# Earlier p5 load and split, earlier GroupNorm factors, and a reordered ScalarE/VectorE hand-over from the convolution phase to the output phase, with a new layout of the buffers that reuse the t1 region

A Trainium2 kernel in raw Bass, reviewed for correctness before it was run.

## The reference

~~~python
import numpy as np
import jax
import jax.numpy as jnp
def _softmax(x, axis=-1):
    return jax.nn.softmax(x, axis=axis)
def _gelu(x):
    return jax.nn.gelu(x, approximate=True)
def _silu(x):
    return jax.nn.silu(x)
def _sigmoid(x):
    return jax.nn.sigmoid(x)
def _layernorm(x, axis=-1, eps=1e-05):
    m = jnp.mean(x, axis=axis, keepdims=True)
    v = jnp.var(x, axis=axis, keepdims=True)
    return (x - m) / jnp.sqrt(v + eps)
def _scatter_add(tgt, idx, src, axis=0):
    return tgt.at[idx].add(src)
def _segment_sum(src, seg, n):
    return jax.ops.segment_sum(src, seg, n)
kernel_name = 'mk_conv_preact_d2_conv_nchw256_r2_78ec61'
def setup_inputs(seed: int=0):
    np.random.seed(seed)
    _w = jnp.asarray
    def _rec_inputs():
        import jax
        import jax.numpy as jnp
        _gk = jax.random.key(seed)
        x = -0.0003929 + 0.9999 * jax.random.normal(jax.random.fold_in(_gk, 1), (16, 128, 32, 32), jnp.float32)
        return x
    x = _rec_inputs()
    def _L0_conv_setup():
        import math
        import jax, jax.numpy as jnp
        from jax import lax
        import numpy as np
        DN = ('NCHW', 'OIHW', 'NCHW')
        key = jax.random.key(seed)
        k0, k1, k2, k3, k4, k5 = jax.random.split(key, 6)
        n, c, h, w = (16, 128, 32, 32)
        x = jax.random.normal(k0, (n, c, h, w), jnp.float32)
        b1 = math.sqrt(3.0 / h)
        p1 = jax.random.uniform(k1, (h, c // 8), jnp.float32, -b1, b1)
        p3 = jax.random.normal(k2, (c, 1, 9, 9), jnp.float32) * 0.05
        p4 = jax.random.normal(k3, (c, 4, 5, 1), jnp.float32) * 0.05
        b5 = math.sqrt(3.0 / (c * w // 8))
        p5 = jax.random.uniform(k4, (c // 8, w, 1, 3 * c), jnp.float32, -b5, b5)
        p6 = jax.random.normal(k5, (c, 1, 1, 3), jnp.float32) * 0.3
        return {'x': x, 'p1': p1, 'p3': p3, 'p4': p4, 'p5': p5, 'p6': p6}
    _L0_conv_all = _L0_conv_setup()
    _L0_conv_in = {k: v for k, v in _L0_conv_all.items() if k in ('p1', 'p3', 'p4', 'p5', 'p6')}
    del _L0_conv_all
    def _L1_conv_setup():
        import jax, jax.numpy as jnp
        import numpy as np
        BN_EPS = 1e-05
        def _haar_details(x):
            B, C, H, W = x.shape
            xb = x.reshape(B, C, H // 2, 2, W // 2, 2)
            p = xb[:, :, :, 0, :, 0]
            q = xb[:, :, :, 0, :, 1]
            r = xb[:, :, :, 1, :, 0]
            s = xb[:, :, :, 1, :, 1]
            cH = (p + q - r - s) * 0.5
            cV = (p - q + r - s) * 0.5
            cD = (p - q - r + s) * 0.5
            return (cH, cV, cD)
        key = jax.random.key(seed)
        k1, k2 = jax.random.split(key)
        B, C, H, W = (8, 128, 64, 64)
        x = jax.random.normal(k1, (B, C, H, W), dtype=jnp.float32)
        conv_w = jax.random.normal(k2, (C, 4 * C), dtype=jnp.float32) * (1.0 / np.sqrt(4 * C))
        gamma = jnp.ones((C,), dtype=jnp.float32)
        beta = jnp.zeros((C,), dtype=jnp.float32)
        return {'x': x, 'conv_w': conv_w, 'gamma': gamma, 'beta': beta}
    _L1_conv_all = _L1_conv_setup()
    _L1_conv_in = {k: v for k, v in _L1_conv_all.items() if k in ('conv_w', 'gamma', 'beta')}
    del _L1_conv_all
    return {'x': x, 'L0_conv_p1': _L0_conv_in['p1'], 'L0_conv_p3': _L0_conv_in['p3'], 'L0_conv_p4': _L0_conv_in['p4'], 'L0_conv_p5': _L0_conv_in['p5'], 'L0_conv_p6': _L0_conv_in['p6'], 'L1_conv_conv_w': _L1_conv_in['conv_w'], 'L1_conv_gamma': _L1_conv_in['gamma'], 'L1_conv_beta': _L1_conv_in['beta']}
def reference(x, L0_conv_p1, L0_conv_p3, L0_conv_p4, L0_conv_p5, L0_conv_p6, L1_conv_conv_w, L1_conv_gamma, L1_conv_beta):
    import jax
    import jax.numpy as jnp
    def _L0_conv_ref(x, p1, p3, p4, p5, p6):
        import math
        import jax, jax.numpy as jnp
        from jax import lax
        import numpy as np
        DN = ('NCHW', 'OIHW', 'NCHW')
        n, c, h, w = x.shape
        t1 = jnp.einsum('nchw,he->ncew', x, p1)
        xp = jnp.pad(x, ((0, 0), (0, 0), (1, 1), (0, 0)))
        t2 = jnp.stack([xp[:, :, k:k + h, :] for k in range(3)], axis=2)
        t3 = lax.conv_general_dilated(t1, p3, (1, 1), ((4, 4), (4, 4)), dimension_numbers=DN, feature_group_count=c)
        t4 = lax.conv_general_dilated(t3, p4, (1, 1), ((2, 2), (0, 0)), dimension_numbers=DN, feature_group_count=c // 4)
        t5 = jnp.einsum('ncew,ewf->ncf', t4, p5[:, :, 0, :])
        t6 = lax.conv_general_dilated(t5[:, :, None, :], p6, (1, 1), ((0, 0), (1, 1)), dimension_numbers=DN, feature_group_count=c)[:, :, 0, :]
        out = jnp.einsum('ncf,nfp->ncp', t6, t2.reshape(n, 3 * c, h * w))
        return (out / math.sqrt(3 * c)).reshape(n, c, h, w)
    def _L1_conv_ref(x, conv_w, gamma, beta):
        import jax, jax.numpy as jnp
        import numpy as np
        BN_EPS = 1e-05
        def _haar_details(x):
            B, C, H, W = x.shape
            xb = x.reshape(B, C, H // 2, 2, W // 2, 2)
            p = xb[:, :, :, 0, :, 0]
            q = xb[:, :, :, 0, :, 1]
            r = xb[:, :, :, 1, :, 0]
            s = xb[:, :, :, 1, :, 1]
            cH = (p + q - r - s) * 0.5
            cV = (p - q + r - s) * 0.5
            cD = (p - q - r + s) * 0.5
            return (cH, cV, cD)
        B, C, H, W = x.shape
        xs = jax.lax.stop_gradient(x)
        cH, cV, cD = _haar_details(xs)
        up = lambda t: jax.image.resize(t, (B, C, H, W), method='bilinear')
        enhanced = jnp.concatenate([x, up(cH), up(cV), up(cD)], axis=1)
        y = jnp.einsum('bchw,oc->bohw', enhanced, conv_w)
        mean = jnp.mean(y, axis=(0, 2, 3), keepdims=True)
        var = jnp.mean((y - mean) ** 2, axis=(0, 2, 3), keepdims=True)
        y_hat = (y - mean) * jax.lax.rsqrt(var + BN_EPS)
        out = jax.nn.relu(y_hat * gamma[None, :, None, None] + beta[None, :, None, None])
        return out
    def _gn(v, G=32, eps=1e-05):
        B_, C_, H_, W_ = v.shape
        g = v.reshape(B_, G, C_ // G, H_, W_)
        m = jnp.mean(g, axis=(2, 3, 4), keepdims=True)
        s = jnp.var(g, axis=(2, 3, 4), keepdims=True)
        return ((g - m) / jnp.sqrt(s + eps)).reshape(v.shape)
    def _ln_c(v, eps=1e-06):
        m = jnp.mean(v, axis=1, keepdims=True)
        s = jnp.var(v, axis=1, keepdims=True)
        return (v - m) / jnp.sqrt(s + eps)
    def _ln_t(v, eps=1e-05):
        m = jnp.mean(v, axis=-1, keepdims=True)
        s = jnp.var(v, axis=-1, keepdims=True)
        return (v - m) / jnp.sqrt(s + eps)
    def _to_tokens(v):
        B_, C_, H_, W_ = v.shape
        return v.reshape(B_, C_, H_ * W_).transpose(0, 2, 1)
    def _from_tokens(t, like):
        B_, C_, H_, W_ = like.shape
        return t.transpose(0, 2, 1).reshape(B_, C_, H_, W_)
    x = x + _L0_conv_ref(_gn(x), L0_conv_p1, L0_conv_p3, L0_conv_p4, L0_conv_p5, L0_conv_p6)
    x = x + _L1_conv_ref(_gn(x), L1_conv_conv_w, L1_conv_gamma, L1_conv_beta)
    return x
_drawn_inputs = setup_inputs
def setup_inputs(seed=0):
    import zlib
    import numpy as np
    out = dict(_drawn_inputs(seed))
    spreads = {'L1_conv_gamma': (1.0, 0.2), 'L1_conv_beta': (0.0, 0.1)}
    factors = {}
    for name, (base, spread) in spreads.items():
        noise = np.random.default_rng([zlib.crc32(name.encode()), seed]).standard_normal(out[name].shape)
        drawn = base * np.exp(spread * noise) if base else spread * noise
        out[name] = jnp.asarray(drawn.astype(out[name].dtype))
    for name, factor in factors.items():
        out[name] = (out[name] * factor).astype(out[name].dtype)
    return out
~~~

## The kernel before

This version passed the check below.

Parts that the change does not touch are left out, as marked.

~~~python
import concourse.bass as bass
from concourse import mybir
from contextlib import ExitStack
F32 = mybir.dt.float32
F32R = mybir.dt.float32r
ALU = mybir.AluOpType
ACT = mybir.ActivationFunctionType
N, C, H, W = 16, 128, 32, 32
HW = H * W
CI = 4
G = C // CI
E = 16
KD, KX, K4 = 9, 9, 5
NF = 3 * C
J = W // 2
JP = J + 2
NO = N + 1
TAPS, MID = 5, 2
TAP_ORDER = (2, 0, 1, 3, 4)
R, B = 8, 4
RS = 5
RESIDENT = 12
D_ORDER = (0, 1, 2, 3, 5, 4, 6, 7)
D_AT = {3: (0,), 4: (1,), 5: (2,), 6: (3, 5), 7: (4, 6)}
BY_SP = 6
TR, DR = 3, 3
JC, JL = 4, 4
GN_EPS = 1e-5
BN_EPS = 1e-5
HALF = HW // 2
ZP = J + 2
WARM, WARM_LAST = 3, 3
PIECES = [(0, slice(0, HALF)), (0, slice(HALF, HW))] + [(n, slice(0, HW)) for n in range(1, N)]
STORES = [(0, 1), (1, 2), (2, 3), (3, 4), (4, 5)] + [(n, min(n + 2, N + 1)) for n in range(5, N + 1, 2)]
TCOLS, MCOLS = CI * TAPS * 2 * E, B * C
ACT_STATS = {4: 0, 7: 1, 10: 2, 13: 3}
BY_ACT = len(ACT_STATS)
EARLY, PER_QUAD = 8, 4
AGGR_AT, ST1_AT, GST_AT = 4, 4, 6
P5_AT = 7
def build(nc, x, p1_blk_in, taps_in, mix_in, p5_in, p6, w_in, gamma, beta, out):
    ctx = ExitStack()
    with ctx:
        def sem(name):
            return ctx.enter_context(nc.semaphore(name))
        base = -(-nc.sbuf_base // 32) * 32
        whole = ctx.enter_context(nc.sbuf_tensor("whole", [128, (nc.sbuf_top - base) // 4 - 8], F32))
        cursor = [base]
        def put(name, shape, dtype=F32):
            t = nc.alloc_sbuf_tensor_at(name, [128] + list(shape), dtype, offset=cursor[0])
            n = 4
            for k in shape:
                n *= k
            cursor[0] += -(-n // 32) * 32
            return t
        ident = put("ident", [128])
        g_mean = put("g_mean", [G, CI])
        p6_sb = put("p6_sb", [3])
        a6 = put("a6", [3, N])
        gb = put("gb", [2])
        sty = put("sty", [N, 12])
# ... lines 62 to 64 left out
        mv1 = put("mv1", [N, 2])
        gs1 = put("gs1", [N, 2])
        rs1 = put("rs1", [3, N])
        st2 = put("st2", [2, 12])
        mv2 = put("mv2", [2, 2])
        gs2 = put("gs2", [2, 2])
        rs2 = put("rs2", [2, 5])
        fin = put("fin", [8])
        minus_half = put("minus_half", [1])
        x_sb = put("x_sb", [N, HW])
        region_t = cursor[0]
        t1_all = put("t1_all", [G * JP + 2, NO])
        t1 = t1_all[:, 0:G * JP, :].rearrange("p (g j) n -> p g j n", j=JP)
        end_t = cursor[0]
        one_quad = CI * JP * NO * 4
        def free_behind(last):
            assert cursor[0] <= region_t + last * one_quad
        cursor[0] = region_t
        d_st = put("d_st", [DR, CI, B, JC * NO])
        free_behind(3)
        at_p5 = cursor[0]
        p5_raw = put("p5_raw", [JC, NF])
        at_w = cursor[0]
        w_raw = put("w_raw", [4, C])
        w_det = put("w_det", [4, C])
        free_behind(5)
        p5_hi = put("p5_hi", [JC, NF], F32R)
        free_behind(7)
        p5_lo = put("p5_lo", [JC, NF], F32R)
        w_f = put("w_f", [5, C])
        zp = put("zp", [J, ZP])
        assert cursor[0] <= end_t
        cursor[0] = at_p5
        w_hi = put("w_hi", [5, C], F32R)
        w_lo = put("w_lo", [5, C], F32R)
        assert cursor[0] <= at_w
        cursor[0] = at_w
        u_sb = put("u_sb", [2, NF])
        cursor[0] = region_t
        g1_hi = put("g1_hi", [(H + 2) * W], F32R)
        g1_lo = put("g1_lo", [(H + 2) * W], F32R)
        t6_hi = put("t6_hi", [3, C], F32R)
        t6_lo = put("t6_lo", [3, C], F32R)
        assert cursor[0] <= at_p5
        cursor[0] = region_t - (N - RESIDENT) * HW * 4
        t4_sb = put("t4_sb", [2, JL, B, JC * NO])
        taps_third = put("taps_third", [TCOLS])
        mix_third = put("mix_third", [MCOLS])
        assert cursor[0] <= region_t
        cursor[0] = end_t
        d_split = put("d_split", [NO, 2, JC, C], F32R)
        end_d = cursor[0]
        cursor[0] = end_t
        y_sb = put("y_sb", [N, HW])
        z3 = put("z3", [2, J, J])
        q6 = put("q6", [NF])
        assert cursor[0] <= end_d
        cursor[0] = end_t
        xa = put("xa", [2, W, G])
        p1_blk = put("p1_blk", [2, C])
        ones_row = put("ones_row", [G])
        x_junk = put("x_junk", [HW])
        assert cursor[0] <= end_d
        cursor[0] = end_d
        taps = put("taps", [2, TCOLS])
        mix = put("mix", [2, MCOLS])
        t3_sb = put("t3_sb", [2, B, J * NO])
        taps_in_turn = [taps[:, 0, :], taps[:, 1, :], taps_third[:, :]]
        mix_in_turn = [mix[:, 0, :], mix[:, 1, :], mix_third[:, :]]
        assert cursor[0] <= nc.sbuf_top
        cursor[0] = end_d
        g2_hi = put("g2_hi", [HW], F32R)
        g2_lo = put("g2_lo", [HW], F32R)
        g1_first = put("g1_first", [HW])
        y_junk = g1_first
        zh = put("zh", [2, ZP, W])
        assert cursor[0] <= nc.sbuf_top
        low = ctx.enter_context(nc.psum_tensor("low", [128, 2048], F32))
        high = ctx.enter_context(nc.psum_tensor("high", [128, 2048], F32))
# ... lines 144 to 150 left out
        ps_o, ps_y = wide
        names = ("const ones pads w_raw p5_raw p6_in p1_in xa x_used act_stats t1_mm t1_hi "
                 "w_det w_f w_hi w_lo conv t3_ev d_mm t4_ev d_hi d_lo p5_hi p5_lo u_part "
                 "st1 gst_mm gst_v gst gst_q rs1 t5 u_act u t6_mm t6_hi t6_lo g1_f g1_hi g1_lo o_half o_mm x1 "
                 "st2 st2_mm st2_v st2_e st2_r g2_hi g2_f g2_lo z_mm z_ev zh y_mm y_rd y y_sums "
                 "fin_s fin_q fin relu res dve pool stored").split()
# ... lines 157 to 162 left out
        def chained(eng, name):
            count = [0]
            def link(ins):
                count[0] += 1
                ins.then_inc(s[name], 1)
                eng.wait_ge(s[name], count[0])
            return link
        def columns_apart(v):
            return v.rearrange("p (r j b) -> p r b j", j=J, b=2)
# ... lines 172 to 181 left out
        def d_views(r, some):
# ... lines 183 to 185 left out
            pair = isinstance(some, slice)
            if r < RS:
                form = "p c b (j n) -> p b c j n" if pair else "p c (j n) -> p c j n"
                src = d_st[:, r % DR, :, some, :].rearrange(form, j=JC)
            else:
                form = "p b (c j n) -> p b c j n" if pair else "p (c j n) -> p c j n"
                src = (ps_d if r < R - 1 else ps_t3)[:, some, 0:J * NO].rearrange(form, c=CI, j=JC)
            return src, pick(0), pick(1)
        def mixed(r, h):
            return r + 1 if r < RS else RS + 2 * (r - RS) + h + 1
        blocks = [(jl, co) for jl in range(JL) for co in range(CI)]
        def shuffle(eng, r, some, done):
            eng.wait_ge(s["t4_ev"], r + 1)
            if r >= DR:
                eng.wait_ge(s["d_lo"], B * (r - DR + 1))
            for jl, co in some:
                eng.dma_start(d_st[32 * jl:32 * jl + 32, r % DR, co].rearrange("p b k -> p (b k)"),
# ... lines 203 to 211 left out
        def _(sp):
            def load_taps(r):
                sp.dma_start(taps_in_turn[r % TR], taps_in[r]).then_inc(taps_sem[r % TR], 16)
            def load_mix(r):
                sp.dma_start(mix_in_turn[r % TR], mix_in[r]).then_inc(mix_sem[r % TR], 16)
            load_x(sp, 0)
            sp.dma_start(p1_blk[:, :, :], p1_blk_in).then_inc(s["p1_in"], 16)
            for n in range(2, N, 2):
                load_x(sp, n)
                if n == N - 4:
                    load_taps(0)
            load_mix(0)
            load_taps(1)
            load_mix(1)
            sp.dma_start(p6_sb[:, :], p6.rearrange("c a b d -> c (a b d)")).then_inc(s["p6_in"], 16)
            sp.dma_start(gb[:, 0:1], gamma.rearrange("(c a) -> c a", a=1),
                         allow_slow_non_contiguous=True).then_inc(s["p6_in"], 16)
            sp.dma_start(gb[:, 1:2], beta.rearrange("(c a) -> c a", a=1),
                         allow_slow_non_contiguous=True).then_inc(s["p6_in"], 16)
            sp.wait_ge(s["x_used"], 2 * (N - RESIDENT))
            sp.wait_ge(s["t1_mm"], NO)
            load_taps(2)
            load_mix(2)
            for r in range(TR, R):
                sp.wait_ge(s["conv"], r - 2)
                load_taps(r)
                sp.wait_ge(s["d_mm"], mixed(r - TR, 1))
                load_mix(r)
                shuffle(sp, r - TR, blocks[:BY_SP], d_in)
                if r == R - 1:
                    sp.dma_start(p5_raw[:, :, :], p5_in).then_inc(s["p5_raw"], 16)
                    sp.dma_start(w_raw[:, :, :], w_in).then_inc(s["w_raw"], 16)
            for r in range(RS):
                shuffled(sp, r)
            sp.wait_ge(s["conv"], R)
            sp.wait_ge(s["d_mm"], mixed(R - 1, 1))
            for n in range(RESIDENT, N):
                load_x(sp, n)
            for first, end in STORES:
                sp.wait_ge(s["res"], end)
                n, rows = PIECES[first]
                if first < 2:
                    dst, src = out[n].rearrange("c h w -> c (h w)")[:, rows], x_sb[:, n, rows]
                else:
                    dst = out[n:n + end - first].rearrange("n c h w -> c n (h w)")
                    src = x_sb[:, n:n + end - first, :]
                sp.dma_start(dst, src).then_inc(s["stored"], 16)
            sp.wait_ge(s["stored"], 16 * len(STORES))
        @block.gpsimd
        def _(pool):
            link = chained(pool, "pool")
            pool.memset(ones_row[:, :], 1.0).then_inc(s["ones"], 1)
            pool.memset(t1_all[:, G * JP:G * JP + 2, :], 0.0)
            pool.memset(t1[:, :, 0:2, :].rearrange("p g j n -> p g (j n)"), 0.0).then_inc(s["pads"], 1)
            pool.memset(ident[:, :], 0.0)
            pool.memset(minus_half[:, :], -0.5)
            link(pool.memset(g_mean[:, :, :], 1.0 / CI))
            pool.affine_select(out=ident[:, :], in_=ident[:, :], compare_op=ALU.not_equal, fill=1.0,
                               base=0, pattern=[[-1, 128]], channel_multiplier=1).then_inc(s["const"], 1)
            link(pool.affine_select(out=g_mean[:, :, :], in_=g_mean[:, :, :], compare_op=ALU.is_ge, fill=0.0,
                                    base=0, pattern=[[-CI, G], [0, CI]], channel_multiplier=1))
            pool.affine_select(out=g_mean[:, :, :], in_=g_mean[:, :, :], compare_op=ALU.is_ge, fill=0.0,
                               base=CI - 1, pattern=[[CI, G], [0, CI]], channel_multiplier=-1
                               ).then_inc(s["const"], 1)
            def w_forms():
                pool.wait_ge(s["w_det"], 1)
                w1, w2, w3, minus_w1 = (w_det[:, k, :] for k in range(4))
                pool.tensor_tensor(w_f[:, 1, :], w2, w3, ALU.add)
                link(pool.tensor_tensor(w_f[:, 3, :], w2, w3, ALU.subtract))
                pool.tensor_tensor(w_f[:, 2, :], w1, w_f[:, 1, :], ALU.subtract)
                link(pool.tensor_tensor(w_f[:, 4, :], minus_w1, w_f[:, 3, :], ALU.subtract))
                pool.tensor_tensor(w_f[:, 1, :], w1, w_f[:, 1, :], ALU.add)
                pool.tensor_tensor(w_f[:, 3, :], minus_w1, w_f[:, 3, :], ALU.add).then_inc(s["w_f"], 1)
            for r in range(RS):
                shuffle(pool, r, blocks[BY_SP:], d_in_pool)
            pool.wait_ge(s["conv"], R)
            for jc in range(JC):
                pool.wait_ge(s["p5_hi"], jc + 1)
                pool.tensor_tensor(p5_lo[:, jc, :], p5_raw[:, jc, :], p5_hi[:, jc, :].bitcast(F32),
                                   ALU.subtract).then_inc(s["p5_lo"], 1)
            w_forms()
            pool.wait_ge(s["gst"], 1)
            pool.tensor_tensor(rs1[:, 1, :], rs1[:, 0, :], minus_half[:, :].broadcast_to([128, N]),
                               ALU.pow).then_inc(s["gst_q"], 1)
            def g1_low(n):
                pool.wait_ge(s["g1_hi"], n + 1)
                pool.tensor_tensor(g1_lo[:, W:W + HW], y_sb[:, n, :], g1_hi[:, W:W + HW].bitcast(F32),
                                   ALU.subtract).then_inc(s["g1_lo"], 1)
            def norm_factors(n):
                b = n % 2
                mean, var, rstd, bias = gs2[:, b, 0:1], *(rs2[:, b, i:i + 1] for i in (1, 3, 4))
                pool.wait_ge(s["st2_e"], n + 1)
                link(pool.tensor_tensor(rstd, var, minus_half[:, :], ALU.pow))
                pool.tensor_scalar(bias, mean, -1.0, rstd, ALU.mult, ALU.mult).then_inc(s["st2_r"], 1)
            def z_columns(n):
                pool.wait_ge(s["z_ev"], n + 1)
                if n >= 2:
                    pool.wait_ge(s["y"], 2 * (n - 1))
                rows = zh[:, n % 2, 1:J + 1, :].rearrange("p i (b j) -> p i b j", b=2)
                pool.tensor_tensor(rows[:, :, 0, :], z3[:, n % 2], zp[:, :, 0:J], ALU.add)
                link(pool.tensor_tensor(rows[:, :, 1, :], z3[:, n % 2], zp[:, :, 2:ZP], ALU.add))
                pool.tensor_copy(zh[:, n % 2, 0:ZP:ZP - 1, :],
                                 zh[:, n % 2, 1:J + 1:J - 1, :]).then_inc(s["zh"], 1)
            def g2_low(n):
                pool.wait_ge(s["g2_f"], n + 1)
                pool.tensor_tensor(g2_lo[:, :], y_sb[:, n, :], g2_hi[:, :].bitcast(F32),
                                   ALU.subtract).then_inc(s["g2_lo"], 1)
            pool.wait_ge(s["w_hi"], 1)
            pool.tensor_tensor(w_lo[:, :, :], w_f[:, :, :], w_hi[:, :, :].bitcast(F32),
                               ALU.subtract).then_inc(s["w_lo"], 1)
            for t in range(N + 2):
# ... lines 323 to 330 left out
            pool.wait_ge(s["fin_s"], 1)
            pool.tensor_tensor(fin[:, 4:5], fin[:, 2:3], minus_half[:, :], ALU.pow).then_inc(s["fin_q"], 1)
        @block.scalar
        def _(act):
            for n in range(1, N, 2):
                load_x(act, n)
            def t1_copy(i):
                ps = ps_t1[i % 4]
                ps = ps.rearrange("p (j g) -> p j g", g=G) if i else ps[:, 0:G].unsqueeze(1).broadcast_to([128, J, G])
                act.wait_ge(s["t1_mm"], i + 1)
                act.copy(t1[:, :, 2:2 + J, (i - 1) % NO].rearrange("p g j -> p j g"), ps).then_inc(s["t1_hi"], 1)
            def x_moments(n):
                act.wait_ge(x_in[n], 16)
# ... lines 344 to 352 left out
            def t4_copy(r):
# ... lines 354 to 356 left out
                if r >= 2:
                    shuffled(act, r - 2)
                act.copy(t4_sb[:, r % 2, :, :, :],
                         ps_d[:, :, 0:J * NO].rearrange("p b (l k) -> p l b k", l=JL)).then_inc(s["t4_ev"], 1)
            def d_high(r):
                if r < RS:
                    shuffled(act, r)
                if r == 0:
                    act.wait_ge(s["act_stats"], 2 * BY_ACT)
                for h in range(2):
                    if r >= RS:
                        act.wait_ge(s["d_mm"], mixed(r, h))
                    src, hi, _ = d_views(r, slice(2 * h, 2 * h + 2))
                    act.copy(hi, src).then_inc(s["d_hi"], 1)
            for r in range(R):
                act.wait_ge(s["conv"], r + 1)
                if r >= 2:
                    act.wait_ge(s["d_mm"], mixed(r - 2, 1))
                act.copy(t3_sb[:, r % 2, :, :], ps_t3[:, :, 0:J * NO]).then_inc(s["t3_ev"], 1)
                if 1 <= r <= RS:
                    t4_copy(r - 1)
                if r == P5_AT:
                    act.wait_ge(s["p5_raw"], 16)
                    for jc in range(JC):
                        act.copy(p5_hi[:, jc, :], p5_raw[:, jc, :]).then_inc(s["p5_hi"], 1)
                for q in D_AT.get(r, ()):
                    d_high(q)
            d_high(R - 1)
            act.wait_ge(s["w_raw"], 16)
            act.copy(w_f[:, 0, :], w_raw[:, 0, :])
            act.mul(w_det[:, 0:3, :], w_raw[:, 1:4, :], 1.0 / 32)
            act.mul(w_det[:, 3, :], w_raw[:, 1, :], -1.0 / 32).then_inc(s["w_det"], 1)
            def middle_of_u(k):
                act.wait_ge(s["t5"], k + 1)
                if k >= 3:
                    act.wait_ge(s["t6_mm"], k - 2)
                scale = p6_sb[:, 1:2] if k == 0 else a6[:, 1, k - 1:k]
                dst = q6[:, :] if k == 0 else u_sb[:, k % 2, :]
                act.activation(dst, t5_bank(k)[:, 0:NF], ACT.Identity, scale=scale).then_inc(s["u_act"], 1)
            def g1_full(n):
                if n >= RESIDENT:
                    act.wait_ge(x_in[n], 2 * 16)
                if n >= 1:
                    act.wait_ge(s["t5"], n + 2)
                act.activation(g1_f(n), x_sb[:, n, :], ACT.Identity, bias=rs1[:, 2, n:n + 1],
                               scale=rs1[:, 1, n:n + 1]).then_inc(s["g1_f"], 1)
            def g1_high(n):
                act.wait_ge(s["g1_f"], n + 1)
                if n >= 1:
                    act.wait_ge(s["o_mm"], n)
                act.copy(g1_hi[:, W:W + HW], g1_f(n)).then_inc(s["g1_hi"], 1)
            def t6_high(n):
                act.wait_ge(s["t6_mm"], n + 1)
                if n >= 1:
                    act.wait_ge(s["o_mm"], n)
                act.copy(t6_hi[:, :, :], ps_t6[:, 0:NF].rearrange("p (k c) -> p k c", k=3)).then_inc(s["t6_hi"], 1)
            def z_evacuate(n):
                z = ps_z[:, 0:J * J].rearrange("p (i j) -> p i j", i=J)
                act.wait_ge(s["z_mm"], n + 1)
                if n >= 1:
                    act.wait_ge(s["zh"], n)
                act.copy(zp[:, :, 1:J + 1], z)
                act.copy(zp[:, :, 0:ZP:ZP - 1], z[:, :, 0:J:J - 1])
                act.mul(z3[:, n % 2], z, 3.0).then_inc(s["z_ev"], 1)
            def y_square(n, parts):
                act.wait_ge(s["y"], 2 * n + 2 - (parts - 1))
                for a in range(parts):
                    if parts > 1 and a:
                        act.wait_ge(s["y"], 2 * n + 2)
                    if n or a:
                        act.wait_ge(s["y_sums"], n + a)
                    rows = y_sb[:, n, :].rearrange("p (i a w) -> p a i w", a=2, w=W)[:, a] if parts > 1 else y_sb[:, n, :]
                    junk = y_junk[:, 0:HALF].rearrange("p (i w) -> p i w", w=W) if parts > 1 else y_junk[:, :]
                    act.activation(junk, rows, ACT.Square, scale=1.0 / 128,
                                   accum_out=y_squares[:, n, a:a + 1]).then_inc(s["y_sums"], 1)
            def g2_full_and_high(n):
                act.wait_ge(s["st2_r"], n + 1)
                act.wait_ge(s["g1_lo"], n + 1)
                norm = dict(bias=rs2[:, n % 2, 4:5], scale=rs2[:, n % 2, 3:4])
                if n >= 1:
                    act.wait_ge(s["y_mm"], n)
                pixels = columns_apart(x_sb[:, n, :])
                act.activation(rows_of(g2_hi[:, :]), pixels, ACT.Identity, **norm).then_inc(s["g2_hi"], 1)
                act.activation(rows_of(y_sb[:, n, :]), pixels, ACT.Identity, **norm).then_inc(s["g2_f"], 1)
            act.wait_ge(s["rs1"], 1)
            act.wait_ge(s["p5_lo"], JC)
            g1_full(0)
            act.wait_ge(s["w_f"], 1)
            act.copy(w_hi[:, :, :], w_f[:, :, :]).then_inc(s["w_hi"], 1)
            middle_of_u(0)
            middle_of_u(1)
            g1_high(0)
            for t in range(N + 2):
                if 1 <= t < N:
                    g1_high(t)
                if t < N:
                    t6_high(t)
                if t + 2 <= N:
                    middle_of_u(t + 2)
                if t >= 2:
                    z_evacuate(t - 2)
                if t >= 4:
                    y_square(t - 4, 1)
                if 1 <= t <= N:
                    g2_full_and_high(t - 1)
                if t + 1 < N:
                    g1_full(t + 1)
            y_square(N - 2, 1)
            y_square(N - 1, 2)
            act.wait_ge(s["fin"], 1)
            for n, sl in PIECES:
                act.activation(y_sb[:, n, sl], y_sb[:, n, sl], ACT.Relu, bias=fin[:, 6:7],
                               scale=fin[:, 5:6]).then_inc(s["relu"], 1)
        @block.tensor
        def _(pe):
# ... lines 472 to 484 left out
            def convolve(r):
# ... lines 486 to 488 left out
                for t in TAP_ORDER:
                    j0, j1 = (2 if t == 0 else 0), (J - 2 if t == TAPS - 1 else J)
                    for ci in range(CI):
                        row = (CI * r + ci) * JP + t
                        w = (ci * TAPS + t) * 2 * E
                        for b in range(B):
                            q = slice(32 * b, 32 * b + 32)
                            mm = pe.matmul(ps_t3[32 * ci:32 * ci + 32, b, j0 * NO:j1 * NO],
                                           taps_in_turn[r % TR][q, w:w + 2 * E],
                                           t1_all[q, row + j0:row + j1, :].rearrange("p j n -> p (j n)"),
                                           start=(t == MID), stop=(t == TAP_ORDER[-1]))
                mm.then_inc(s["conv"], 1)
            def mix_product(r):
                pe.wait_ge(mix_sem[r % TR], 16 * (r // TR + 1))
                pe.wait_ge(s["t3_ev"], r + 1)
                if r == 0:
                    pe.wait_ge(s["t1_hi"], NO)
                elif r <= RS:
                    pe.wait_ge(s["t4_ev"], r)
                if r < RS:
                    for b in range(B):
                        mm = pe.matmul(ps_d[:, b, 0:J * NO], mix_in_turn[r % TR][:, C * b:C * b + C], t3_sb[:, r % 2, b, :],
                                       start=True, stop=True)
                    mm.then_inc(s["d_mm"], 1)
                    return
                n = JC * NO
                if r == RS:
                    pe.wait_ge(s["st1"], 1)
                    pe.wait_ge(s["const"], 2)
# ... lines 518 to 521 left out
                for h in range(2):
                    if r == R - 2:
                        pe.wait_ge(s["d_lo"], B * D_ORDER.index(r - 1) + 2 * h + 2)
                    elif r == RS and h:
                        pe.wait_ge(s["gst_v"], 1)
# ... lines 527 to 541 left out
            def t5_product(k):
                if k >= 3:
                    pe.wait_ge(s["u"], k)
                elif k == 0:
                    pe.wait_ge(s["p5_lo"], JC)
                    pe.wait_ge(s["d_lo"], B * R)
                n = (k - 1) % NO
                for jc in range(JC):
# ... lines 550 to 556 left out
            pe.wait_ge(x_in[0], 16)
            pe.wait_ge(s["d_lo"], B * (R - 1))
            keep_clock(WARM, ps_t6)
            def out_product(n):
# ... lines 561 to 601 left out
            def y_product(n):
                if n >= 1:
                    pe.wait_ge(s["y_rd"], n)
                for hh in range(2):
                    q = slice(HALF * hh, HALF * hh + HALF)
                    mm = split_product(ps_y[:, q], (w_hi[:, 0, :], w_lo[:, 0, :]), (g2_hi[:, q], g2_lo[:, q]),
                                       True, True)
                mm.then_inc(s["y_mm"], 1)
# ... lines 610 to 631 left out
        def _(dve):
            link = chained(dve, "dve")
            def x_statistics(n, hh):
                dve.bn_stats(st1[:, n, 6 * hh:6 * hh + 6], x_sb[:, n, HALF * hh:HALF * hh + HALF]
# ... lines 636 to 642 left out
            def d_low(r):
                for b in range(B):
                    dve.wait_ge(s["d_hi"], 2 * D_ORDER.index(r) + b // 2 + 1)
                    src, hi, lo = d_views(r, b)
                    dve.tensor_tensor(lo, src, hi.bitcast(F32), ALU.subtract).then_inc(s["d_lo"], 1)
            halves = [(n, hh) for n in (*range(RESIDENT, N), *range(BY_ACT, RESIDENT)) for hh in range(2)]
            for n, hh in halves[:EARLY]:
                x_statistics(n, hh)
            for r in range(R):
                done = EARLY + PER_QUAD * r
                for half in halves[done:done + PER_QUAD]:
                    x_statistics(*half)
                if r == AGGR_AT:
                    dve.wait_ge(s["x_used"], len(halves))
                    for n in range(BY_ACT, N):
                        ins = dve.bn_aggr(mv1[:, n, :], st1[:, n, :])
                    link(ins)
                if r == ST1_AT:
                    dve.wait_ge(s["act_stats"], 2 * BY_ACT)
                    mean, second = (mv1[:, BY_ACT:N, k] for k in range(2))
                    link(dve.tensor_tensor(rs1[:, 0, BY_ACT:N], mean, mean, ALU.mult))
                    dve.tensor_tensor(second, second, rs1[:, 0, BY_ACT:N], ALU.add).then_inc(s["st1"], 1)
                if r == GST_AT:
                    dve.wait_ge(s["gst_mm"], 1)
                    dve.tensor_copy(gs1[:, :, :].rearrange("p n a -> p (n a)"), ps_gst).then_inc(s["gst_v"], 1)
                    dve.wait_ge(s["gst_v"], 1)
                    link(dve.tensor_tensor(rs1[:, 0, :], gs1[:, :, 0], gs1[:, :, 0], ALU.mult))
                    link(dve.tensor_tensor(rs1[:, 0, :], gs1[:, :, 1], rs1[:, 0, :], ALU.subtract))
                    dve.tensor_scalar(rs1[:, 0, :], rs1[:, 0, :], 0.0, GN_EPS, ALU.max, ALU.add).then_inc(s["gst"], 1)
                for q in D_AT.get(r, ()):
                    d_low(q)
            d_low(R - 1)
            dve.wait_ge(s["gst_q"], 1)
            link(dve.scalar_tensor_tensor(rs1[:, 2, :], gs1[:, :, 0], -1.0, rs1[:, 1, :], ALU.mult, ALU.mult))
            dve.wait_ge(s["p6_in"], 16 * 3)
            link(dve.tensor_scalar(p6_sb[:, :], p6_sb[:, :], float(NF) ** -0.5, None, ALU.mult))
            for d in range(3):
                last = dve.tensor_scalar(a6[:, d, :], rs1[:, 1, :], p6_sb[:, d:d + 1], None, ALU.mult)
            last.then_inc(s["rs1"], 1)
            def u_views(k):
                dst = q6[:, :] if k == 0 else u_sb[:, k % 2, :]
                return dst, *(p6_sb[:, d:d + 1] if k == 0 else a6[:, d, k - 1:k] for d in (0, 2))
            def u_previous(k):
                dst, tap, _ = u_views(k)
                dve.wait_ge(s["u_act"], k + 1)
                for to, n, frm in ((C, 2 * C, 0), (1, C - 1, 2 * C)):
                    ins = dve.scalar_tensor_tensor(dst[:, to:to + n], t5_bank(k)[:, frm:frm + n], tap,
                                                   dst[:, to:to + n], ALU.mult, ALU.add)
                ins.then_inc(s["u_part"], 1)
            def u_next(k):
                dst, _, tap = u_views(k)
                dve.wait_ge(s["u_part"], max(1, 2 * k))
                for to, n, frm in ((0, 2 * C, C), (2 * C, C - 1, 1)):
                    ins = dve.scalar_tensor_tensor(dst[:, to:to + n], t5_bank(k)[:, frm:frm + n], tap,
                                                   dst[:, to:to + n], ALU.mult, ALU.add)
                ins.then_inc(s["u_part"] if k else s["u"], 1)
            def u_mean(k):
                dst, _, _ = u_views(k)
                dve.wait_ge(s["u_part"], 2 * k + 1)
                if k == 1:
                    dve.wait_ge(s["u"], 1)
                dve.scalar_tensor_tensor(dst, q6[:, :], rs1[:, 2, k - 1:k], dst, ALU.mult, ALU.add
                                         ).then_inc(s["u"], 1)
            def x1_add(n, hh):
# ... lines 707 to 710 left out
            def x1_statistics(n):
                b = n % 2
                for hh in range(2):
                    dve.wait_ge(s["x1"], 2 * n + hh + 1)
                    ins = dve.bn_stats(st2[:, b, 6 * hh:6 * hh + 6], x_sb[:, n, HALF * hh:HALF * hh + HALF])
                link(ins)
                link(dve.bn_aggr(mv2[:, b, :], st2[:, b, :]))
                dve.tensor_scalar(mv2[:, b, 1:2], mv2[:, b, 0:1], mv2[:, b, 0:1], mv2[:, b, 1:2],
                                  ALU.mult, ALU.add).then_inc(s["st2"], 1)
            def norm_factors(n):
                b = n % 2
# ... lines 722 to 725 left out
                dve.wait_ge(s["st2_v"], n + 1)
                link(dve.tensor_scalar(minus_var, mean, mean, square, ALU.mult, ALU.subtract))
                link(dve.tensor_scalar(minus_var, minus_var, -1.0, 0.0, ALU.mult, ALU.max))
                dve.tensor_scalar(var, minus_var, GN_EPS, None, ALU.add).then_inc(s["st2_e"], 1)
            def t6_low(n):
                dve.wait_ge(s["t6_hi"], n + 1)
                dve.tensor_tensor(t6_lo[:, :, :], ps_t6[:, 0:NF].rearrange("p (k c) -> p k c", k=3),
                                  t6_hi[:, :, :].bitcast(F32), ALU.subtract).then_inc(s["t6_lo"], 1)
            def y_views(n):
                return (v.rearrange("p (i a w) -> p a i w", a=2, w=W) for v in (y_sb[:, n, :], ps_y[:, :]))
            def y_neighbours(n):
                yr, pr = y_views(n)
                dve.wait_ge(s["zh"], n + 1)
                dve.wait_ge(s["y_mm"], n + 1)
                for a in range(2):
                    ins = dve.tensor_tensor(yr[:, a], pr[:, a], zh[:, n % 2, 2 * a:2 * a + J, :], ALU.add)
                ins.then_inc(s["y_rd"], 1)
            def y_own(n):
                yr, _ = y_views(n)
                dve.wait_ge(s["y_rd"], n + 1)
                for a in range(2):
                    dve.scalar_tensor_tensor(yr[:, a], zh[:, n % 2, 1:J + 1, :], 3.0, yr[:, a], ALU.mult, ALU.add,
                                             accum_out=y_sums[:, n, a:a + 1]).then_inc(s["y"], 1)
            def g1_low_first():
                dve.wait_ge(s["g1_hi"], 1)
                dve.tensor_tensor(g1_lo[:, W:W + HW], g1_f(0), g1_hi[:, W:W + HW].bitcast(F32),
                                  ALU.subtract).then_inc(s["g1_lo"], 1)
            def g2_low_last():
                dve.wait_ge(s["g2_f"], N)
                dve.tensor_tensor(g2_lo[:, :], y_sb[:, N - 1, :], g2_hi[:, :].bitcast(F32),
                                  ALU.subtract).then_inc(s["g2_lo"], 1)
            u_previous(0)
            u_next(0)
            u_previous(1)
            u_next(1)
            u_mean(1)
            g1_low_first()
            for t in range(N + 3):
                if 1 <= t <= N:
                    x1_add(t - 1, 0)
                if t == N + 1:
                    g2_low_last()
                if t >= 3:
                    y_neighbours(t - 3)
                if 1 <= t <= N:
                    x1_add(t - 1, 1)
                    x1_statistics(t - 1)
                if t < N:
                    t6_low(t)
                if 1 <= t <= N:
                    norm_factors(t - 1)
                y, u = t - 3, t + 2
                if u <= N:
                    u_previous(u)
                if y >= 0:
                    y_own(y)
                if u <= N:
                    u_next(u)
                if u <= N:
                    u_mean(u)
            link(dve.memset(y_squares[:, 0:N - 1, 1:2], 0.0))
            dve.wait_ge(s["y"], 2 * N)
            link(dve.tensor_reduce(fin[:, 1:2], y_sums, mybir.AxisListType.XY, ALU.add))
            link(dve.tensor_scalar(fin[:, 1:2], fin[:, 1:2], -1.0 / (N * HW), None, ALU.mult))
            link(dve.tensor_scalar(fin[:, 7:8], fin[:, 1:2], fin[:, 1:2], -BN_EPS, ALU.mult, ALU.add))
            dve.wait_ge(s["y_sums"], N + 1)
            link(dve.tensor_reduce(fin[:, 2:3], y_squares, mybir.AxisListType.XY, ALU.add))
            dve.tensor_scalar(fin[:, 2:3], fin[:, 2:3], fin[:, 7:8], BN_EPS, ALU.subtract, ALU.max
                              ).then_inc(s["fin_s"], 1)
            dve.wait_ge(s["fin_q"], 1)
            link(dve.tensor_tensor(fin[:, 5:6], fin[:, 4:5], gb[:, 0:1], ALU.mult))
            dve.tensor_scalar(fin[:, 6:7], fin[:, 1:2], fin[:, 5:6], gb[:, 1:2], ALU.mult, ALU.add).then_inc(s["fin"], 1)
            for i, (n, sl) in enumerate(PIECES):
                dve.wait_ge(s["relu"], i + 1)
# ... lines 800 to 819 left out
def kernel(x, L0_conv_p1, L0_conv_p3, L0_conv_p4, L0_conv_p5, L0_conv_p6, L1_conv_conv_w, L1_conv_gamma,
# ... lines 821 to 842 left out
    args = [nc.dram_tensor(k, v.shape, mybir.dt.from_np(v.dtype), kind="ExternalInput").ap()
            for k, v in arrays.items()]
    out = nc.dram_tensor("out", (N, C, H, W), F32, kind="ExternalOutput").ap()
# ... lines 846 to 849 left out
~~~

## The change

The change shortens the stretch between the last convolution round and the first output product. `p5_raw` is loaded one SP trip earlier, the GroupNorm factors and `a6` are finished at round `GST_AT`, and `d_high(4)`/`d_low(4)` move up one round. ScalarE and VectorE then prepare `g1_hi` and `g1_lo` for image 0 before the first `u` work, and the `w_hi` split is postponed until after it. The buffers over the dead `t1_all` region are laid out again so that each is written only once the quads beneath it have been consumed.

~~~diff
--- before.py
+++ after.py
@@ -20,9 +20,9 @@
 R, B = 8, 4
 RS = 5
 RESIDENT = 12
 D_ORDER = (0, 1, 2, 3, 5, 4, 6, 7)
-D_AT = {3: (0,), 4: (1,), 5: (2,), 6: (3, 5), 7: (4, 6)}
+D_AT = {3: (0,), 4: (1,), 5: (2,), 6: (3, 5, 4), 7: (6,)}
 BY_SP = 6
 TR, DR = 3, 3
 JC, JL = 4, 4
 GN_EPS = 1e-5
@@ -83,23 +83,24 @@
         d_st = put("d_st", [DR, CI, B, JC * NO])
         free_behind(3)
         at_p5 = cursor[0]
         p5_raw = put("p5_raw", [JC, NF])
-        at_w = cursor[0]
+        at_hi = cursor[0]
+        p5_hi = put("p5_hi", [JC, NF], F32R)
+        free_behind(6)
+        p5_lo = put("p5_lo", [JC, NF], F32R)
+        free_behind(7)
+        at_u = cursor[0]
         w_raw = put("w_raw", [4, C])
         w_det = put("w_det", [4, C])
-        free_behind(5)
-        p5_hi = put("p5_hi", [JC, NF], F32R)
-        free_behind(7)
-        p5_lo = put("p5_lo", [JC, NF], F32R)
         w_f = put("w_f", [5, C])
         zp = put("zp", [J, ZP])
         assert cursor[0] <= end_t
         cursor[0] = at_p5
         w_hi = put("w_hi", [5, C], F32R)
         w_lo = put("w_lo", [5, C], F32R)
-        assert cursor[0] <= at_w
-        cursor[0] = at_w
+        assert cursor[0] <= at_hi
+        cursor[0] = at_u
         u_sb = put("u_sb", [2, NF])
         cursor[0] = region_t
         g1_hi = put("g1_hi", [(H + 2) * W], F32R)
         g1_lo = put("g1_lo", [(H + 2) * W], F32R)
@@ -234,17 +235,17 @@
             load_mix(2)
             for r in range(TR, R):
                 sp.wait_ge(s["conv"], r - 2)
                 load_taps(r)
+                if r == R - 2:
+                    sp.dma_start(p5_raw[:, :, :], p5_in).then_inc(s["p5_raw"], 16)
                 sp.wait_ge(s["d_mm"], mixed(r - TR, 1))
                 load_mix(r)
                 shuffle(sp, r - TR, blocks[:BY_SP], d_in)
-                if r == R - 1:
-                    sp.dma_start(p5_raw[:, :, :], p5_in).then_inc(s["p5_raw"], 16)
-                    sp.dma_start(w_raw[:, :, :], w_in).then_inc(s["w_raw"], 16)
+            sp.wait_ge(s["conv"], R)
+            sp.dma_start(w_raw[:, :, :], w_in).then_inc(s["w_raw"], 16)
             for r in range(RS):
                 shuffled(sp, r)
-            sp.wait_ge(s["conv"], R)
             sp.wait_ge(s["d_mm"], mixed(R - 1, 1))
             for n in range(RESIDENT, N):
                 load_x(sp, n)
             for first, end in STORES:
@@ -283,17 +284,16 @@
                 pool.tensor_tensor(w_f[:, 1, :], w1, w_f[:, 1, :], ALU.add)
                 pool.tensor_tensor(w_f[:, 3, :], minus_w1, w_f[:, 3, :], ALU.add).then_inc(s["w_f"], 1)
             for r in range(RS):
                 shuffle(pool, r, blocks[BY_SP:], d_in_pool)
-            pool.wait_ge(s["conv"], R)
+            pool.wait_ge(s["gst"], 1)
+            pool.tensor_tensor(rs1[:, 1, :], rs1[:, 0, :], minus_half[:, :].broadcast_to([128, N]),
+                               ALU.pow).then_inc(s["gst_q"], 1)
             for jc in range(JC):
                 pool.wait_ge(s["p5_hi"], jc + 1)
                 pool.tensor_tensor(p5_lo[:, jc, :], p5_raw[:, jc, :], p5_hi[:, jc, :].bitcast(F32),
                                    ALU.subtract).then_inc(s["p5_lo"], 1)
             w_forms()
-            pool.wait_ge(s["gst"], 1)
-            pool.tensor_tensor(rs1[:, 1, :], rs1[:, 0, :], minus_half[:, :].broadcast_to([128, N]),
-                               ALU.pow).then_inc(s["gst_q"], 1)
             def g1_low(n):
                 pool.wait_ge(s["g1_hi"], n + 1)
                 pool.tensor_tensor(g1_lo[:, W:W + HW], y_sb[:, n, :], g1_hi[:, W:W + HW].bitcast(F32),
                                    ALU.subtract).then_inc(s["g1_lo"], 1)
@@ -438,15 +438,16 @@
                 pixels = columns_apart(x_sb[:, n, :])
                 act.activation(rows_of(g2_hi[:, :]), pixels, ACT.Identity, **norm).then_inc(s["g2_hi"], 1)
                 act.activation(rows_of(y_sb[:, n, :]), pixels, ACT.Identity, **norm).then_inc(s["g2_f"], 1)
             act.wait_ge(s["rs1"], 1)
-            act.wait_ge(s["p5_lo"], JC)
             g1_full(0)
-            act.wait_ge(s["w_f"], 1)
-            act.copy(w_hi[:, :, :], w_f[:, :, :]).then_inc(s["w_hi"], 1)
+            act.wait_ge(s["d_lo"], B * (D_ORDER.index(RS - 1) + 1))
+            g1_high(0)
             middle_of_u(0)
             middle_of_u(1)
-            g1_high(0)
+            act.wait_ge(s["w_f"], 1)
+            act.wait_ge(s["p5_lo"], JC)
+            act.copy(w_hi[:, :, :], w_f[:, :, :]).then_inc(s["w_hi"], 1)
             for t in range(N + 2):
                 if 1 <= t < N:
                     g1_high(t)
                 if t < N:
@@ -670,16 +671,17 @@
                     link(dve.tensor_tensor(rs1[:, 0, :], gs1[:, :, 1], rs1[:, 0, :], ALU.subtract))
                     dve.tensor_scalar(rs1[:, 0, :], rs1[:, 0, :], 0.0, GN_EPS, ALU.max, ALU.add).then_inc(s["gst"], 1)
                 for q in D_AT.get(r, ()):
                     d_low(q)
+                if r == GST_AT:
+                    dve.wait_ge(s["gst_q"], 1)
+                    link(dve.scalar_tensor_tensor(rs1[:, 2, :], gs1[:, :, 0], -1.0, rs1[:, 1, :], ALU.mult, ALU.mult))
+                    dve.wait_ge(s["p6_in"], 16 * 3)
+                    link(dve.tensor_scalar(p6_sb[:, :], p6_sb[:, :], float(NF) ** -0.5, None, ALU.mult))
+                    for d in range(3):
+                        last = dve.tensor_scalar(a6[:, d, :], rs1[:, 1, :], p6_sb[:, d:d + 1], None, ALU.mult)
+                    last.then_inc(s["rs1"], 1)
             d_low(R - 1)
-            dve.wait_ge(s["gst_q"], 1)
-            link(dve.scalar_tensor_tensor(rs1[:, 2, :], gs1[:, :, 0], -1.0, rs1[:, 1, :], ALU.mult, ALU.mult))
-            dve.wait_ge(s["p6_in"], 16 * 3)
-            link(dve.tensor_scalar(p6_sb[:, :], p6_sb[:, :], float(NF) ** -0.5, None, ALU.mult))
-            for d in range(3):
-                last = dve.tensor_scalar(a6[:, d, :], rs1[:, 1, :], p6_sb[:, d:d + 1], None, ALU.mult)
-            last.then_inc(s["rs1"], 1)
             def u_views(k):
                 dst = q6[:, :] if k == 0 else u_sb[:, k % 2, :]
                 return dst, *(p6_sb[:, d:d + 1] if k == 0 else a6[:, d, k - 1:k] for d in (0, 2))
             def u_previous(k):
@@ -753,14 +755,14 @@
             def g2_low_last():
                 dve.wait_ge(s["g2_f"], N)
                 dve.tensor_tensor(g2_lo[:, :], y_sb[:, N - 1, :], g2_hi[:, :].bitcast(F32),
                                   ALU.subtract).then_inc(s["g2_lo"], 1)
+            g1_low_first()
             u_previous(0)
             u_next(0)
             u_previous(1)
             u_next(1)
             u_mean(1)
-            g1_low_first()
             for t in range(N + 3):
                 if 1 <= t <= N:
                     x1_add(t - 1, 0)
                 if t == N + 1:
~~~

## The check

The check is the build for the chip, then a run in the instruction-level simulator with its race detector on. The run must end, and the outputs must be finite and agree with the reference within bounds. The ways it can end:

A. it passes
B. a data race: two accesses to the same memory (SBUF, PSUM or DRAM) that nothing orders, a PSUM bank conflict among them
C. a semaphore race: a wait that different increments can meet, or an increment or clear that is not ordered with a wait and can change what the wait sees
D. deadlock or hang: instructions wait on each other for ever, whether the build finds the cycle, the simulator stops, or the run times out
E. NaN or inf turns up in an output or on the way
F. wrong values: finite, but they differ from the reference by more than the check allows
G. a read of memory that was never written or still holds another tile's data, or an access out of bounds
H. the build refuses the kernel: no space, an operand or instruction that the hardware rules do not allow, or a check of the builder such as low-precision accumulation
I. the chip stops the program with an error

## The review, before the run

Byte offsets below are from `region_t`. One quad is 4·18·17·4 = 4896 bytes, and `end_t` is at 39328.

**Layout after the change.**
- `d_st` 0–13056, `p5_raw` –19200, `p5_hi` –25344, `p5_lo` –31488 (`at_u`).
- `w_raw` 31488–33536, `w_det` 33536–35584, `w_f` –38144, `zp` –39296.
- `w_hi`/`w_lo` end at 18176, below `at_hi`. Every layout assertion holds.

**Least trusted: `u_sb` over `w_raw`/`w_det`.**
- `u_sb` starts at `at_u` and holds two slots of 1536 bytes. Slot 1 is 33024–34560, which covers `w_raw[3]`, `w_det[0]` (33536–34048) and `w_det[1]` (34048–34560).
- Its first writer is `middle_of_u(1)` on ScalarE, with `dst = u_sb[:, k % 2, :]` and k = 1.
- GpSimd reads the same two rows as `w1` and `w2` in `w_forms()`. The only increment that reports those reads done to another engine is `s["w_f"]`, until GpSimd has waited for `w_hi`.
- The old ScalarE order was `act.wait_ge(s["w_f"], 1)`, the `w_hi` copy, then `middle_of_u(0)` and `(1)`. The new order runs both `middle_of_u` calls before that wait.

Other paths that could order the two:
- `middle_of_u(1)` waits only for `t5 >= 2`.
- `t5_product(0)` waits for `p5_lo >= JC` and `d_lo >= B * R`. GpSimd posts `p5_lo` before it enters `w_forms()`, and `d_lo` comes from VectorE.
- `t5_product(1)` has no further visible wait.
- ScalarE's earlier waits on `rs1` and `d_lo` come from VectorE. VectorE's only new GpSimd input is `gst_q`, posted before `p5_lo`.
- The `pool` chain is waited on only by GpSimd, and `w_lo` follows `w_hi`, which now comes later still.

No path remains. The left-out lines of `t5_product` are a possible hiding place. A wait there on `w_lo` would deadlock, because `w_hi` now follows `middle_of_u(1)`.

ScalarE's own `w_det` write and its later `u_sb` write are separated by the wait for `g1_f` in `g1_high(0)`. This code elsewhere also puts semaphores between dependent instructions of one engine.

In time, six small GpSimd operations probably finish before two rounds of t5 products. The numbers may therefore come out right, but the accesses are unordered. Slot 0 is first written by `middle_of_u(2)`, after the `w_f` wait, so it is safe.

**Checked and found safe.**
- `p5_raw` loads at SP trip 6 after `conv >= 4`. It lies in quads 2–3, and convolution 4 starts reading past 19584.
- `p5_hi` is written after ScalarE waits for `conv >= 8`. `p5_lo` inherits this through `p5_hi`, so GpSimd's removed `conv` wait is not missed.
- `w_raw` is loaded after `sp.wait_ge(s["conv"], R)`.
- `w_hi` over `p5_raw` waits for `p5_lo >= JC`, so both readers are finished.
- `g1_hi` is exactly `d_st` slot 0 and `g1_lo` is slot 1. Their last users are rounds 3 and 4. ScalarE waits for `d_lo >= 4*(5+1) = 24`, which covers both, and `g1_low_first` inherits it through `g1_hi`.
- `g1_first` overlaps `mix[:, 1]` and `t3_sb[:, 0]`. ScalarE has already waited for `d_mm >= 11` in `d_high(7)`.
- `D_AT` visits 0,1,2,3,5,4,6,7, which matches `D_ORDER`, so the `d_hi`/`d_lo` counts hold.
- No cycle: GpSimd issues its round-4 shuffle before waiting for `gst`. SP's round-4 shuffle needs `conv 5`, `d_mm 5`, `t4_ev 5` and `d_lo 8`, all reached before ScalarE blocks on `d_high(4)`. VectorE posts `gst` before it waits for `gst_q`.
- `a6` and `p6_sb` reach ScalarE through `rs1`, and return to VectorE through `u_act`.
- The `g1_lo` increments come from VectorE and then GpSimd, still kept apart through `o_mm`.
- Shapes, dtypes and arithmetic are unchanged.

Chances: A 0.13, B 0.78, C 0.01, D 0.03, E 0.01, F 0.02, G 0.01, H 0.01, I 0.00.

Forecast: B.

## The result

The version failed with a data race.

~~~text
RaceCondition: Single-core race (core 0)
WRITE(u_sb_76) without proper synchronization with prior op READ(w_det_71) which is Pool instruction #71, but this WRITE is only synchronized with Pool instructions through #69.
Prior Instruction I-304 :  PL TensorTensor out=[dt.float32@w_f_72_set+384:[[640, 128], [1, 128]]] in=[dt.float32@w_det_71_set+128:[[512, 128], [1, 128]], dt.float32@w_det_71_set+256:[[512, 128], [1, 128]]] op=AluOpType.subtract  update:S[s_pool]++1
Current Instruction I-685 : ACT Activation wait:S[s_t5]>=2 out=[dt.float32@u_sb_76_set+384:[[768, 128], [1, 384]]] in=[dt.float32@high_set+1024:[[2048, 128], [1, 384]], 0, dt.float32@a6_52_set+16:[[48, 128], [1, 1]], 0] func=ActivationFunctionType.Identity  update:S[s_u_act]++1
~~~

## The repair

A later version passed the same check. Against the failing version:

~~~diff
--- before.py
+++ after.py
@@ -91,22 +91,22 @@
         free_behind(7)
         at_u = cursor[0]
         w_raw = put("w_raw", [4, C])
         w_det = put("w_det", [4, C])
         w_f = put("w_f", [5, C])
         zp = put("zp", [J, ZP])
         assert cursor[0] <= end_t
         cursor[0] = at_p5
         w_hi = put("w_hi", [5, C], F32R)
-        w_lo = put("w_lo", [5, C], F32R)
+        u_sb = put("u_sb", [2, NF])
         assert cursor[0] <= at_hi
         cursor[0] = at_u
-        u_sb = put("u_sb", [2, NF])
+        w_lo = put("w_lo", [5, C], F32R)
         cursor[0] = region_t
         g1_hi = put("g1_hi", [(H + 2) * W], F32R)
         g1_lo = put("g1_lo", [(H + 2) * W], F32R)
         t6_hi = put("t6_hi", [3, C], F32R)
         t6_lo = put("t6_lo", [3, C], F32R)
         assert cursor[0] <= at_p5
         cursor[0] = region_t - (N - RESIDENT) * HW * 4
         t4_sb = put("t4_sb", [2, JL, B, JC * NO])
         taps_third = put("taps_third", [TCOLS])
@@ -433,25 +433,25 @@
                 act.wait_ge(s["st2_r"], n + 1)
                 act.wait_ge(s["g1_lo"], n + 1)
                 norm = dict(bias=rs2[:, n % 2, 4:5], scale=rs2[:, n % 2, 3:4])
                 if n >= 1:
                     act.wait_ge(s["y_mm"], n)
                 pixels = columns_apart(x_sb[:, n, :])
                 act.activation(rows_of(g2_hi[:, :]), pixels, ACT.Identity, **norm).then_inc(s["g2_hi"], 1)
                 act.activation(rows_of(y_sb[:, n, :]), pixels, ACT.Identity, **norm).then_inc(s["g2_f"], 1)
             act.wait_ge(s["rs1"], 1)
+            act.wait_ge(s["p5_lo"], JC)
             g1_full(0)
             act.wait_ge(s["d_lo"], B * (D_ORDER.index(RS - 1) + 1))
             g1_high(0)
             middle_of_u(0)
             middle_of_u(1)
             act.wait_ge(s["w_f"], 1)
-            act.wait_ge(s["p5_lo"], JC)
             act.copy(w_hi[:, :, :], w_f[:, :, :]).then_inc(s["w_hi"], 1)
             for t in range(N + 2):
                 if 1 <= t < N:
                     g1_high(t)
                 if t < N:
                     t6_high(t)
                 if t + 2 <= N:
                     middle_of_u(t + 2)
                 if t >= 2:
~~~

## Which parts matter

Each of these was run through the same check:

- only the part of the repair at lines 100 to 103 (from `w_lo = put("w_lo", [5, C], F32R)`) of the failing version: passed the check
- only the part of the repair at lines 442 to 442 (from `g1_full(0)`) of the failing version: failed with a data race, as before
- only the part of the repair at lines 448 to 448 (from `act.wait_ge(s["p5_lo"], JC)`) of the failing version: failed with a data race, as before

## Why

**The fault.** `u_sb` reuses the bytes of `w_raw` and part of `w_det`, and two orders had kept the two uses apart: the `w_f` wait, which the change moved to after the first write of `u_sb`, and the path through `gst_q` and `rs1`, which the change cut by moving the `gst_q` post ahead of `w_forms()`.

With `at_u` at 31488 bytes past `region_t`, `w_det` covers 33536–35584. Each slot of `u_sb` is 1536 bytes, so slot 1 covers 33024–34560. It overlaps `w_det[0]` (33536–34048) and `w_det[1]` (34048–34560).

The overlap is not new. Before the change, `u_sb` started at `at_w`, where `w_raw` and `w_det` also started, so slot 1 lay over the same rows. It was safe because ScalarE ran `act.wait_ge(s["w_f"], 1)` and the `w_hi` copy before `middle_of_u(0)` and `middle_of_u(1)`, and also because it waited for `rs1` before them, which VectorE posted after waiting for `gst_q`, then posted by GpSimd after `w_forms()`. GpSimd posts `w_f` on the last operation of `w_forms()`, after every read of `w_det`. The change put both `middle_of_u` calls ahead of the `w_f` wait, and the `gst_q` post ahead of `w_forms()`.

**The message.**
- The write goes to `u_sb_76_set+384`, which is element 384 of a `[2, 384]` buffer, so slot 1.
- Its scale is `a6_52_set+16`, which is `a6[:, 1, 0]`, and it waits for `s_t5]>=2`. That is `middle_of_u(1)`.
- The read is `link(pool.tensor_tensor(w_f[:, 3, :], w2, w3, ALU.subtract))`. Its input at `w_det_71_set+128` is `w2`, i.e. `w_det[1]`.

The write is ordered after GpSimd only "through #69". The subtract is #71, and the add ahead of it in `w_forms()` fits #70. The last `p5_lo` subtraction then fits #69. That matches the latest path found in the printed lines: GpSimd posts `p5_lo`, `t5_product(0)` waits for `p5_lo >= JC`, and `t5 >= 2` carries the order to ScalarE. The path ends before `w_forms()` begins.

**The repair.** The layout lines remove the fault, and the runs of parts confirm this: that part alone passed.
- `u_sb` now follows `w_hi` in the `p5_raw` area, at 15616–18688, below `at_hi` at 19200. It no longer touches `w_det`. The readers of `p5_raw` finish before `p5_lo` reaches `JC`, and the first `u_sb` write comes after that through `t5`.
- `w_lo` moves to `at_u`, 31488–34048, over `w_raw` and `w_det[0]`. GpSimd writes it only after `pool.wait_ge(s["w_hi"], 1)`. ScalarE posts `w_hi` after waiting for `w_f`, so all reads of `w_raw` and `w_det` are finished.

This cures the fault, because the conflicting accesses no longer share bytes.

The other two lines move `act.wait_ge(s["p5_lo"], JC)` to before `g1_full(0)`. They have nothing to do with this race. Adding the early wait alone still raced, and so did removing the late one alone. `p5_lo` is posted before `w_forms()`, so no placement of that wait covers the reads in it. With the new layout, the order through `t5` is enough for `u_sb` without the early wait.

Putting `act.wait_ge(s["w_f"], 1)` back before `middle_of_u(1)` would restore the old order (not run). It would give up part of the intended overlap.

**Not settled.** The message names the read as the prior operation, but the evidence does not say whether the bad order occurred in simulated time at the later reads of `w1` or was only possible. It also does not say why the read of `w2` was reported rather than a read of `w1`.

## On a chip

Harm is possible on a chip. The architecture page of the Trainium skill says engines run in parallel and synchronize only through semaphores, so if ScalarE's slot-1 write lands before GpSimd has read `w1` or `w2`, the sums in `w_f` that use the overwritten row are built from `u` values. Whether real timing would ever produce that order is not shown by any run.

## The review in hindsight

The review named the fault and the right letter before the run. The deciding step was to compute the new byte ranges and then look for a path from GpSimd's reads to ScalarE's write: "The only increment that reports those reads done to another engine is `s["w_f"]`." It then tested the remaining candidates, `p5_lo`, `rs1`, `gst_q` and the `pool` chain, and saw that `p5_lo` is posted "before it enters `w_forms()`". The tool's "only synchronized with Pool instructions through #69" fits that finding. For the lines it could not see, it argued that a wait on `w_lo` there would deadlock; that left a wait on `w_f` in those lines unexcluded.

One remark rests on nothing shown: "six small GpSimd operations probably finish before two rounds of t5 products". No timing supports it. It was hedged, and the forecast stayed B.

## What to carry to other kernels

When a wait is moved later on an engine, list every instruction that used to follow it and now precedes it, and check each one's input and output bytes against every buffer sharing that memory. A wait may protect an aliased buffer that its own name does not mention, as `w_f` protected `u_sb` here. Waiting on a semaphore that an engine posted earlier, such as `p5_lo`, does not show that what the engine does after the post is finished. Moving the buffer onto bytes whose earlier readers and writers are already ordered before its first write can cure the race without giving up the new order; the buffer that takes its old place needs the same check.
